# A change to a kernel

A Trainium2 kernel in raw Bass. Each change is traced through the code before it is run; then its result is given, and at the end why.

## The inputs

From the reference program:

~~~python
kernel_name = 'mk_prb_d1_jaxref_r8_e9d5bd'
_drawn_inputs = setup_inputs
def setup_inputs(seed: int=0):
    np.random.seed(seed)
    _w = jnp.asarray
    def _L0_attn_setup():
        import jax, jax.numpy as jnp
        import numpy as np
        EMB, KDIM, B, S = (128, 64, 8, 256)
        key = jax.random.key(seed)
        kx, kq, kk, kv1, kv2 = jax.random.split(key, 5)
        def xavier(k, shape):
            fan_in, fan_out = shape
            lim = (6.0 / (fan_in + fan_out)) ** 0.5
            return jax.random.uniform(k, shape, jnp.float32, -lim, lim)
        return {'x': jax.random.normal(kx, (B, S, EMB), jnp.float32), 'w_q': xavier(kq, (EMB, KDIM)), 'w_k': xavier(kk, (EMB, KDIM)), 'w_v1': xavier(kv1, (EMB, KDIM)), 'w_v2': xavier(kv2, (KDIM, EMB))}
    _L0_attn_in = _L0_attn_setup()
    def _L0_ffn_setup():
        import jax, jax.numpy as jnp
        import numpy as np
        E = 16
        H = 128
        F = 256
        TOP_K = 1
        B, S = (2, 128)
        key = jax.random.key(seed)
        ks = jax.random.split(key, 7)
        s = 0.02
        return {'hidden_states': jax.random.normal(ks[0], (B, S, H), jnp.float32), 'w_router': jax.random.normal(ks[1], (E, H), jnp.float32) * s, 'gate_up_proj': jax.random.normal(ks[2], (E, H, 2 * F), jnp.float32) * s, 'down_proj': jax.random.normal(ks[3], (E, F, H), jnp.float32) * s, 'w_gate': jax.random.normal(ks[4], (F, H), jnp.float32) * s, 'w_up': jax.random.normal(ks[5], (F, H), jnp.float32) * s, 'w_down': jax.random.normal(ks[6], (H, F), jnp.float32) * s}
    _L0_ffn_in = _L0_ffn_setup()
    _d = {'L0_attn_x': _L0_attn_in['x'], 'L0_attn_w_q': _L0_attn_in['w_q'], 'L0_attn_w_k': _L0_attn_in['w_k'], 'L0_attn_w_v1': _L0_attn_in['w_v1'], 'L0_attn_w_v2': _L0_attn_in['w_v2'], 'L0_ffn_w_router': _L0_ffn_in['w_router'], 'L0_ffn_gate_up_proj': _L0_ffn_in['gate_up_proj'], 'L0_ffn_down_proj': _L0_ffn_in['down_proj'], 'L0_ffn_w_gate': _L0_ffn_in['w_gate'], 'L0_ffn_w_up': _L0_ffn_in['w_up'], 'L0_ffn_w_down': _L0_ffn_in['w_down']}
    _x0 = _d['L0_attn_x']
    _d['L0_attn_x'] = jax.random.normal(jax.random.fold_in(jax.random.key(seed), 1), (4, 1024, 128), dtype=_x0.dtype)
    del _x0
    return _d
def setup_inputs(seed=0):
    import zlib
    import numpy as np
    out = dict(_drawn_inputs(seed))
    spreads = {}
    factors = {'L0_ffn_w_router': 8.0,
     'L0_ffn_gate_up_proj': 8.0,
     'L0_ffn_down_proj': 8.0,
     'L0_ffn_w_gate': 6.961,
     'L0_ffn_w_up': 6.905,
     'L0_ffn_w_down': 6.879}
    for name, (base, spread) in spreads.items():
        noise = np.random.default_rng([zlib.crc32(name.encode()), seed]).standard_normal(out[name].shape)
        drawn = base * np.exp(spread * noise) if base else spread * noise
        out[name] = jnp.asarray(drawn.astype(out[name].dtype))
    for name, factor in factors.items():
        out[name] = (out[name] * factor).astype(out[name].dtype)
    return out
~~~

## The kernel

This version passes the check below. Parts that the changes do not touch are left out, as marked.

~~~python
from contextlib import ExitStack
import numpy as np
import concourse.bass as bass
import concourse.mybir as mybir
from concourse.alu_op_type import AluOpType as ALU
ACT = mybir.ActivationFunctionType
AX = mybir.AxisListType
F32 = mybir.dt.float32
F32R = mybir.dt.float32r
BF16 = mybir.dt.bfloat16
I32 = mybir.dt.int32
U32 = mybir.dt.uint32
U16 = mybir.dt.uint16
P = 128
GT = 4
GC = GT * P
EPS = 1e-5
MASKED = -3.0e38
NO_TOKEN = 1 << 20
def build(nc, x, w_small, w_gate_up, w_down, scratch, y_rows, out):
    B, S, EMB = x.shape
    NT = B * S // P
    NG = NT // GT
    BT = S // P
    BG = BT // GT
    NE, FE = w_down.shape[1], w_down.shape[2]
    KD = 64
    FC = FE // P
    NS = scratch.shape[0] // P
    NP = NS // 2
    ROW = P + 1
    VR = P + NE
    EB = NE // B
# ... lines 34 to 39 left out
    WS = V20 + P
    assert w_small.shape[1] == WS
    STEPS = GT + 2 * GT
    with ExitStack() as ctx:
        top = [(nc.sbuf_base + 31) // 32 * 32]
        def size(shape, dt):
            n = 2 if dt in (BF16, U16) else 4
            for d in shape[1:]:
                n *= d
            return (n + 31) // 32 * 32
        def sb(name, shape, dt=F32):
            t = nc.alloc_sbuf_tensor_at(name, shape, dt, offset=top[0])
            top[0] += size(shape, dt)
            return t
        def overlay(start, parts):
            got = []
            for name, shape, dt in parts:
                got.append(nc.alloc_sbuf_tensor_at(name, shape, dt, offset=start))
                start += size(shape, dt)
            return got, start
        res = sb("res", [P, NT, P])
        expert_out = nc.alloc_sbuf_tensor_at("expert_out", [P, NT, P], F32, offset=top[0])
        rows = sb("rows", [P, NT, ROW])
        qk_all = sb("qk_all", [P, NT * P])
        vr_all = sb("vr_all", [P, NT, VR])
        weh = sb("weh", [P, NE, 2 * FE], F32R)
        we_raw = nc.alloc_sbuf_tensor_at("we_raw", [P, NE, 2 * FE], F32, offset=top[0])
        wel = sb("wel", [P, NE, 2 * FE], F32R)
        wed = sb("wed", [P, NE, FE])
        identf = sb("identf", [P, P])
        identb = sb("identb", [P, P], BF16)
        causal = sb("causal", [P, P], BF16)
        before = sb("before", [P, P], BF16)
# ... lines 73 to 96 left out
        att_start = top[0]
# ... lines 98 to 100 left out
        a, a_end = overlay(top[0], [(f"xn{u}", [P, GT, P], F32) for u in range(2)]
                           + [(f"xth{u}", [P, GC], F32R) for u in range(2)]
                           + [(f"xtl{u}", [P, GC], F32R) for u in range(2)]
                           + [(f"sg{c}", [P, GC], F32) for c in range(FC)]
                           + [(f"h{c}", [P, GC], F32) for c in range(FC)]
                           + [("hot_eq", [P, BT, NE], F32), ("hot_sel", [P, BT, NE], F32),
                              ("hot_first", [P, BT], F32), ("xt", [P, GC], F32)])
        (xn, xth, xtl, sg, h), (hot_eq, hot_sel, hot_first, xt) = [a[2 * n:2 * n + 2] for n in range(5)], a[10:]
        c, c_end = overlay(att_start, [(f"prob{i}", [P, (i + 1) * P], F32) for i in range(BT)]
                           + [(f"pt{n}", [P, GC], F32) for n in range(2)])
        prob, pt = c[:BT], c[BT:]
        (rt_slots, rt_over, rt_small), b_end = overlay(c_end, [
            ("rt_slots", [P, NE, NT], F32), ("rt_over", [1, NS, NE], F32), ("rt_small", [P, 4, NE], F32)])
        d, d_end = overlay(att_start, [(f"xeh{q}", [P, 2, P], F32R) for q in range(2)]
                           + [(f"xel{q}", [P, 2, P], F32R) for q in range(2)]
                           + [(f"esg{q}", [P, 2, FE], F32) for q in range(2)]
                           + [(f"eh{q}", [P, 2, FE], F32) for q in range(2)]
                           + [(f"eht{q}", [P, 2, FC, P], F32) for q in range(2)]
                           + [(f"y{q}", [P, 2, P], F32) for q in range(NY)])
        (xeh, xel, esg, eh, eht), y = [d[2 * n:2 * n + 2] for n in range(5)], d[10:]
        assert max(a_end, b_end, d_end) <= nc.sbuf_usable_end, (a_end, b_end, d_end, nc.sbuf_usable_end)
        def psum(name, cols):
            return ctx.enter_context(nc.psum_tensor(name, [P, cols], F32))
        big = [psum(f"big{n}", 2 * GC) for n in range(2)]
        mid = [psum(f"mid{n}", GC) for n in range(2)]
        acc = [psum(f"acc{n}", GC) for n in range(2)]
        def sem(name, n=None):
            if n is None:
                return ctx.enter_context(nc.semaphore(name))
            return [ctx.enter_context(nc.semaphore(f"{name}{i}")) for i in range(n)]
# ... lines 131 to 156 left out
        rden_ready, att_added, out_written = sem("rden_ready"), sem("att_added", 2), sem("out_written")
        xe_loaded, ids_kept = sem("xe_loaded", 2), sem("ids_kept")
        xet_done, xeh_ready, xel_ready = sem("xet_done"), sem("xeh_ready"), sem("xel_ready")
        egu_done, esg_ready, eh_ready = sem("egu_done"), sem("esg_ready"), sem("eh_ready")
        eht_done, eht_ready = sem("eht_done"), sem("eht_ready")
        ey_done, y_ready, y_sent = sem("ey_done"), sem("y_ready"), sem("y_sent", NY)
        y_back, y_summed = sem("y_back", 2 * B), sem("y_summed")
# ... lines 164 to 168 left out
        block = ctx.enter_context(nc.Block())
        def flat(ap):
            return ap.rearrange("p a b -> p (a b)")
        def spread(ap, n):
            return ap[:, :, None].to_broadcast([ap.shape[0], ap.shape[1], n])
        def repeat(ap, n):
            return ap[:, None, :].to_broadcast([ap.shape[0], n, ap.shape[1]])
        def phase_a(eng, step):
            step(0, True)
            with eng.Fori(1, B - 1) as b:
                step(b, True)
            step(B - 1, False)
        def phase_c(eng, first_half, second_half, routing=None):
            first_half(0, True)
            if routing:
                routing()
            with eng.Fori(1, B) as b:
                second_half(b - 1, b)
                first_half(b, False)
            second_half(B - 1, None)
        def phase_d(eng, step):
            for p in range(10):
                step(p, p % 2, (p - 2) // NY)
            with eng.Fori(0, (NP - 12) // 6) as i:
                for k in range(6):
                    step(6 * i + 10 + k, k % 2, 6 // NY * i + (8 + k) // NY, (8 + k) % NY)
            for p in range(NP - 2, NP + 2):
                step(p, p % 2, (p - 2) // NY)
        def live(p, loop):
            return loop or 0 <= p < NP
        SENT = [sum(used_tiles for used_tiles in ([2] * (NP - 1) + [1])[r::NY]) for r in range(NY)]
        def used(p):
            return 1 if isinstance(p, int) and p == NP - 1 else 2
        @block.sync
        def _(sp):
            def load_x(b):
                sp.dma_start(res[:, b * BT:(b + 1) * BT, :], x_tiles[:, b * BT:(b + 1) * BT, :]
                             ).then_inc(x_loaded[b], 16)
            def load_x_group(u):
                t = slice(u * GT, (u + 1) * GT)
                sp.dma_start(res[:, t, :], x_tiles[:, t, :]).then_inc(x_group_loaded[u], 16)
            for u in range(2):
                load_x_group(u)
# ... lines 212 to 222 left out
            def load_raw(col):
                for half in range(2):
                    at_half = slice(half * KD, (half + 1) * KD)
                    sp.dma_start(q_raw[at_half, :], qk_all[0:KD, bass.ds(col, S)]).then_inc(raw_ready, 16)
                    sp.dma_start(k_raw[at_half, :], qk_all[KD:P, bass.ds(col, S)]
                                 ).then_inc(raw_ready, 16)
            def store(t):
                sp.dma_start(out_tiles[:, bass.ds(t, GT), :], res[:, bass.ds(t, GT), :]).then_inc(out_written, 16)
            for u in range(2):
                sp.wait_ge(qk_kept[u], FIRST + 1)
# ... lines 233 to 244 left out
            def load_rows(first_slot, q):
                sp.dma_start(xe[q][:, :, :],
                             scratch[bass.ds(first_slot, 2 * P), :].rearrange("(v p) r -> p v r", p=P)
                             ).then_inc(xe_loaded[q], 16)
# ... lines 249 to 253 left out
            with sp.Fori(2, NP // 2) as i:
                first_slot = [sp.snap((2 * i + q) * 2 * P) for q in range(2)]
                used = [sp.snap(2 * i + q - 1) for q in range(2)]
                for q in range(2):
                    sp.wait_ge(xet_done, used[q])
                    sp.wait_ge(ids_kept, used[q])
                    load_rows(first_slot[q], q)
            for r in range(NY):
                sp.wait_ge(y_sent[r], 16 * SENT[r])
            for g in range(BG * B):
                t = slice(g * GT, (g + 1) * GT)
                sp.dma_start(expert_out[:, t, :], y_tiles[:, t, :]).then_inc(y_back[g], 16)
            for g in range(BG * B):
                sp.wait_ge(y_summed, g + 1)
                store(g * GT)
            sp.wait_ge(out_written, 16 * B * BG)
            sp.wait_ge(scratch_blank, 16)
        @block.gpsimd
        def _(pool):
            for s in primed:
                pool.sem_inc(s, FIRST)
            pool.memset(identf[:, :], 0.0).then_inc(const_step, 1)
            pool.memset(minus_half[:, :], -0.5).then_inc(const_made, 1)
            pool.wait_ge(const_step, 1)
            pool.affine_select(out=identf[:, :], in_=identf[:, :], compare_op=ALU.not_equal, fill=1.0, base=0,
                               pattern=[[-1, P]], channel_multiplier=1).then_inc(const_made, 1)
            def rsqrt(b, u):
                first_batch = isinstance(b, int) and b == 0
                t = slice(u * GT, (u + 1) * GT)
                if first_batch or u == 0:
                    pool.wait_ge(var_ready, u + 1 if first_batch else b + 2)
                pool.tensor_tensor(rstd[:, t], var[:, t], minus_half[:, :], ALU.pow).then_inc(rstd_ready, 1)
            pool.wait_ge(const_made, 2)
# ... lines 287 to 311 left out
            def scaled_rows(b, u):
                t = bass.ds((2 * b + u) * GT, GT)
                pool.wait_ge(score_ready, 2 * b + u + 1)
                pool.tensor_tensor(rows[:, t, 0:P], xn[u][:, :, :], spread(score[:, t], P), ALU.mult
                                   ).then_inc(rows_kept[u], 1)
# ... lines 317 to 322 left out
            def step(b, more):
                scaled_rows(b, 0)
                if more:
                    for u in range(2):
                        rsqrt(b + 1, u)
                weights_lo(b, 0)
                scaled_rows(b, 1)
                for k in range(1, EB if more else EB - 1):
                    weights_lo(b, k)
# ... lines 332 to 340 left out
                                        rows[:, t, :], None).then_inc(row_sent[t % FLY], 16)
            weights_lo(B - 1, EB - 1)
            for p in range(NP):
                pool.wait_ge(ids_kept, p + 1)
                pool.wait_ge(y_ready, p + 1)
                for t in range(2 * p, 2 * p + used(p)):
                    pool.indirect_dma_start(y_rows, bass.IndirectOffsetOnAxis(ap=ids[:, t:t + 1], axis=0),
                                            y[p % NY][:, t % 2, :], None, bounds_check=NT * P - 1,
                                            oob_is_err=False).then_inc(y_sent[p % NY], 16)
        @block.vector
        def _(dve):
            mean_e, m2_e, mean_o, m2_o = (stats[:, :, i] for i in (1, 2, 4, 5))
            def ln_tiles(b, u):
                if u is None:
                    return slice(0, BT), b * (BT + 6) + 6
                return slice(u * GT, (u + 1) * GT), u * (GT + 6)
            def statistics(b, tiles):
                if not (isinstance(b, int) and b == 0):
                    dve.wait_ge(rstd_ready, 2 * b)
# ... lines 360 to 362 left out
            def statistics_2(b, u=None):
                t, n0 = ln_tiles(b, u)
                dve.wait_ge(ln_step, n0 + (BT if u is None else GT))
                dve.tensor_tensor(total[:, t], mean_e[:, t], mean_o[:, t], ALU.add).then_inc(ln_step, 1)
                dve.tensor_tensor(diff[:, t], mean_e[:, t], mean_o[:, t], ALU.subtract).then_inc(ln_step, 1)
                dve.tensor_tensor(m2[:, t], m2_e[:, t], m2_o[:, t], ALU.add).then_inc(ln_step, 1)
            def statistics_3(b, u=None):
                t, n0 = ln_tiles(b, u)
                dve.wait_ge(ln_step, n0 + (BT if u is None else GT) + 3)
                if u is None:
                    dve.wait_ge(xn_ready[1], b * GT)
                dve.tensor_scalar(mean[:, t], total[:, t], 0.5, None, ALU.mult).then_inc(ln_step, 1)
                dve.tensor_tensor(sq[:, t], diff[:, t], diff[:, t], ALU.mult).then_inc(ln_step, 1)
            def statistics_4(b, u=None):
                t, n0 = ln_tiles(b, u)
                dve.wait_ge(ln_step, n0 + (BT if u is None else GT) + 5)
                dve.scalar_tensor_tensor(out=both[:, t], in0=sq[:, t], scalar=P / 4, in1=m2[:, t], op0=ALU.mult,
                                         op1=ALU.add).then_inc(ln_step, 1)
            def statistics_5(b, u=None):
                t, n0 = ln_tiles(b, u)
                dve.wait_ge(ln_step, n0 + (BT if u is None else GT) + 6)
                dve.tensor_scalar(var[:, t], both[:, t], 1.0 / P, EPS, ALU.mult, ALU.add).then_inc(var_ready, 1)
            def normalize(b, u):
                t0 = (2 * b + u) * GT
# ... lines 387 to 393 left out
            def xt_lo(b, u):
                dve.wait_ge(xth_ready[u], b + 1)
                dve.tensor_tensor(xtl[u][:, :], xt[:, :], xth[u][:, :].bitcast(F32), ALU.subtract
                                  ).then_inc(xtl_ready[u], 1)
            def hidden(b, u, c):
                g = 2 * b + u
                dve.wait_ge(sg_ready[c], g + 1)
                dve.wait_ge(ffn_done, FIRST + g)
                dve.tensor_tensor(h[c][:, :], sg[c][:, :], big[c][:, GC:2 * GC], ALU.mult).then_inc(h_ready[c], 1)
            def add_shared(b, u):
                g = 2 * b + u
                dve.wait_ge(ffn_done, FIRST + g + 1)
                r = flat(res[:, bass.ds(g * GT, GT), :])
                dve.tensor_tensor(r, acc[u][:, :], r, ALU.add).then_inc(shared_added[u], 1)
            def top_logit(b, u):
                g = 2 * b + u
                dve.wait_ge(vr_kept[u], FIRST + 2 * b + 2)
                dve.tensor_reduce(highest[:, bass.ds(g * GT, GT)], vr_all[:, bass.ds(g * GT, GT), P:VR], AX.X,
                                  ALU.max).then_inc(top_ready, 1)
            def to_score(b, u):
                s = score[:, bass.ds((2 * b + u) * GT, GT)]
                dve.wait_ge(tanh_ready, 2 * b + u + 1)
                dve.tensor_scalar(s, s, 0.5, 0.5, ALU.mult, ALU.add).then_inc(score_ready, 1)
# ... lines 417 to 433 left out
            def group_statistics(u):
                dve.wait_ge(x_group_loaded[u], 16)
                statistics(0, range(u * GT, (u + 1) * GT))
                for part in (statistics_2, statistics_3, statistics_4, statistics_5):
                    part(0, u)
# ... lines 439 to 447 left out
            def step(b, more):
                if not (isinstance(b, int) and b == 0):
                    add_shared(b - 1, 1)
                else:
                    normalize(0, 1)
                top_logit(b, 0)
                if more:
                    statistics(b + 1, range(BT // 2))
                hidden(b, 0, 0)
                if more:
                    statistics(b + 1, range(BT // 2, BT - 2))
                xt_lo(b, 1)
                to_score(b, 0)
                hidden(b, 0, 1)
                if more:
                    statistics(b + 1, range(BT - 2, BT))
                    for part in (statistics_2, statistics_3, statistics_4, statistics_5):
                        part(b + 1)
                top_logit(b, 1)
                if not more:
                    split_q_lo(0, 0)
                    split_k(0, 0)
                add_shared(b, 0)
                to_score(b, 1)
                if more:
                    normalize(b + 1, 0)
                choose(b, 0)
                hidden(b, 1, 0)
                choose(b, 1)
                if more:
                    xt_lo(b + 1, 0)
                choose(b, 2)
                if more:
                    hidden(b, 1, 1)
                    choose(b, 3)
                else:
                    choose(b, 3)
                    hidden(b, 1, 1)
                if more:
                    normalize(b + 1, 1)
                if isinstance(b, int) and b == 0:
                    for n in range(2, B):
                        dve.wait_ge(x_loaded[n], 16)
# ... lines 491 to 505 left out
            def sum_tiles():
                dve.wait_ge(onehot_ready, B)
                dve.tensor_tensor_scan(flat(upto_tile[:, :, :]), flat(same_expert[:, :, :]), flat(onehot[:, :, :]),
                                       0.0, ALU.mult, ALU.add).then_inc(tiles_summed, 1)
            padded, ends, starts, rounded = (rt_small[:, n, :] for n in range(4))
            def place_experts():
# ... lines 512 to 514 left out
                dve.wait_ge(starts_step, 1)
                dve.tensor_scalar(padded, rounded, -ROUND, None, ALU.add).then_inc(starts_step, 1)
                dve.wait_ge(starts_step, 2)
                dve.tensor_tensor_scan(ends, ones_e[:, :], padded, 0.0, ALU.mult, ALU.add).then_inc(starts_step, 1)
                dve.wait_ge(starts_step, 3)
                dve.tensor_tensor(starts, ends, padded, ALU.subtract).then_inc(starts_step, 1)
            def place_tokens():
                dve.wait_ge(starts_step, 4)
                dve.tensor_tensor(rt_slots[:, :, :], mid[0][:, :].rearrange("p (e t) -> p e t", t=NT),
                                  spread(starts, NT), ALU.add).then_inc(ranks_used, 1)
                dve.wait_ge(ranks_used, 1)
                dve.tensor_tensor(rt_slots[:, :, :], rt_slots[:, :, :], onehot[:, :, :], ALU.mult
# ... lines 527 to 530 left out
            def name_experts():
                dve.tensor_tensor(rt_over[:, :, :], spread(slot_first[:, :], NE), repeat(ends[0:1, :], NS), ALU.is_ge
                                  ).then_inc(table_step, 1)
                dve.wait_ge(table_step, 1)
                dve.tensor_reduce(tile_expert[:, :], rt_over[:, :, :], AX.X, ALU.add).then_inc(table_step, 1)
                dve.wait_ge(table_step, 2)
                dve.tensor_scalar(tile_expert[:, :], tile_expert[:, :], float(NE - 1), None, ALU.min
                                  ).then_inc(table_step, 1)
                dve.wait_ge(table_step, 3)
                pairs = tile_expert[:, :].rearrange("p (n v) -> p n v", v=2)
                dve.scalar_tensor_tensor(out=pair_code[:, 2:2 + NP], in0=pairs[:, :, 1], scalar=float(1 << CODE),
                                         in1=pairs[:, :, 0], op0=ALU.mult, op1=ALU.add).then_inc(table_step, 1)
                dve.wait_ge(table_step, 4)
                dve.scalar_tensor_tensor(out=step_experts[:, :], in0=pair_code[:, 0:NP + 2],
                                         scalar=float(1 << 2 * CODE), in1=pair_code[:, 2:NP + 4], op0=ALU.mult,
                                         op1=ALU.add).then_inc(experts_ready, 1)
            def row_max(b, i):
                dve.wait_ge(s_done, FIRST + b * BT + i + 1)
                dve.tensor_reduce(negmax[:, i:i + 1], big[i % 2][:, 0:(i + 1) * P], AX.X, ALU.max,
                                  negate=True).then_inc(max_ready, 1)
            def sums(b):
                dve.wait_ge(exp_done, FIRST + b * BT + BT)
                for g in range(BG):
                    dve.wait_ge(att_added[g], FIRST + b)
                dve.reciprocal(rden[:, :], den[:, :]).then_inc(rden_ready, 1)
            def add_attention(b, g):
                dve.wait_ge(rden_ready, FIRST + b + 1)
                dve.wait_ge(pv_done, FIRST + b * STEPS + (STEPS if g else GT))
                for t in range(GT):
                    r = flat(res[:, bass.ds(b * BT + g * GT + t, 1), :])
                    last = dve.scalar_tensor_tensor(
                        out=r, in0=acc[g][:, t * P:(t + 1) * P], scalar=rden[:, g * GT + t:g * GT + t + 1],
                        in1=r, op0=ALU.mult, op1=ALU.add)
                last.then_inc(att_added[g], 1)
            def first_half(b, first):
                if first:
                    sum_tiles()
                    for i in range(BT - 2):
                        row_max(b, i)
                        if i == 1:
                            split_k(0, 1)
                            split_q_lo(0, 1)
                            add_shared(B - 1, 1)
                            place_experts()
                            place_tokens()
                        if i == 3:
                            name_experts()
                row_max(b, BT - 2)
                row_max(b, BT - 1)
                if not first:
                    add_attention(b - 1, 1)
            def second_half(b, following):
                sums(b)
                if following is None:
                    add_attention(b, 0)
                    return
                split_k(following, 0)
                split_q_lo(following, 0)
                add_attention(b, 0)
                row_max(following, 0)
                split_q_lo(following, 1)
                row_max(following, 1)
                split_k(following, 1)
                for i in range(2, BT - 2):
                    row_max(following, i)
            phase_c(dve, first_half, second_half)
            def step(p, q, sent=None, r=None):
                loop = r is not None
                if live(p - 1, loop):
                    dve.wait_ge(eht_done, p)
                    dve.wait_ge(ey_done, max(p - 2, 0) if not loop else p - 2)
                    n = used(p - 1)
                    dve.tensor_copy(eht[1 - q][:, 0:n, :, :].rearrange("p v c t -> p (v c t)"),
                                    mid[1][:, 0:n * FC * P]).then_inc(eht_ready, 1)
                if live(p, loop):
                    dve.wait_ge(esg_ready, p + 1)
                    n = used(p)
                    dve.tensor_tensor(eh[q][:, 0:n, :], esg[q][:, 0:n, :],
                                      big[q][:, :].rearrange("p (v f) -> p v f", v=2)[:, 0:n, FE:2 * FE],
                                      ALU.mult).then_inc(eh_ready, 1)
                if live(p + 2, loop):
                    rows_lo(p + 2, q)
            def rows_lo(p, q):
                dve.wait_ge(xeh_ready, p + 1)
                n = used(p)
                dve.tensor_tensor(flat(xel[q][:, 0:n, :]), mid[0][:, 0:n * P],
                                  flat(xeh[q][:, 0:n, :]).bitcast(F32), ALU.subtract).then_inc(xel_ready, 1)
                dve.tensor_copy(ids[:, bass.ds(2 * p, 2)], xe[q][:, :, P].bitcast(U32)).then_inc(ids_kept, 1)
            rows_lo(0, 0)
            add_attention(B - 1, 1)
            rows_lo(1, 1)
            phase_d(dve, step)
            for g in range(BG * B):
                t = slice(g * GT, (g + 1) * GT)
                dve.wait_ge(att_added[g % BG], FIRST + B)
                dve.wait_ge(y_back[g], 16)
                dve.tensor_tensor(flat(res[:, t, :]), flat(res[:, t, :]), flat(expert_out[:, t, :]), ALU.add
                                  ).then_inc(y_summed, 1)
        @block.scalar
        def _(act):
            def keep_xt(b, u):
                act.wait_ge(xt_done[u], FIRST + b + 1)
                if not (isinstance(b, int) and b == 0 and u == 0):
                    act.wait_ge(vr_done[1 - u], b + u)
                    act.wait_ge(xtl_ready[1 - u], b + u)
                act.copy(xt[:, :], acc[u][:, :]).then_inc(xt_kept[u], 1)
                act.wait_ge(xt_kept[u], b + 1)
                act.wait_ge(gu_done[1], 2 * b + u - 1) if not (isinstance(b, int) and b == 0) else None
                act.copy(xth[u][:, :], xt[:, :]).then_inc(xth_ready[u], 1)
            def keep(b, u):
                g = 2 * b + u
                act.wait_ge(vr_done[u], b + 1)
                act.copy(vr_all[:, bass.ds(g * GT, GT - 1), :],
                         mid[0][:, 0:(GT - 1) * VR].rearrange("p (t n) -> p t n", n=VR)).then_inc(vr_kept[u], 1)
                act.copy(flat(vr_all[:, bass.ds(g * GT + GT - 1, 1), :]), acc[u][:, 0:VR]).then_inc(vr_kept[u], 1)
                act.wait_ge(qk_done[u], b + 1)
                act.copy(qk_all[:, bass.ds(g * GC, GC)], mid[1][:, :]).then_inc(qk_kept[u], 1)
            def gate(b, u, c):
                g = 2 * b + u
                act.wait_ge(gu_done[c], g + 1)
                act.wait_ge(h_ready[c], FIRST + g)
                act.activation(sg[c][:, :], big[c][:, 0:GC], ACT.Silu).then_inc(sg_ready[c], 1)
            def score_tanh(b, u):
                t = bass.ds((2 * b + u) * GT, GT)
                act.wait_ge(top_ready, 2 * b + u + 1)
                act.activation(score[:, t], highest[:, t], ACT.Tanh, scale=0.5).then_inc(tanh_ready, 1)
            def weights_hi(b, k):
                e = EB * b + k
                act.copy(flat(weh[:, bass.ds(e, 1), :]), flat(we_raw[:, bass.ds(e, 1), :])).then_inc(weh_ready, 1)
            def step(b, more):
                keep(b, 0)
                score_tanh(b, 0)
                gate(b, 0, 0)
                keep_xt(b, 1)
                gate(b, 0, 1)
                if not more:
                    split_q_hi(0, 0)
                if isinstance(b, int):
                    act.wait_ge(we_loaded[b], 16)
                weights_hi(b, 0)
                keep(b, 1)
                score_tanh(b, 1)
                weights_hi(b, 1)
                gate(b, 1, 0)
                if more:
                    keep_xt(b + 1, 0)
                weights_hi(b, 2)
                gate(b, 1, 1)
                if more:
                    weights_hi(b, 3)
                if isinstance(b, int) and b == 0:
                    for n in range(1, B - 1):
                        act.wait_ge(we_loaded[n], 16)
            def split_q_hi(b, half):
                cols = slice(half * S // 2, (half + 1) * S // 2)
                act.wait_ge(raw_ready, 64 * b + 64)
                act.wait_ge(s_done, FIRST + b * BT)
                act.mul(q_hl[:, cols], q_raw[:, cols], float(KD) ** -0.5).then_inc(q_hi_ready, 1)
            def load_table(function):
                act.activation(table_use[:, :], minus_half[:, 0:1], function)
            act.wait_ge(const_made, 1)
# ... lines 692 to 698 left out
            def exp(b, i):
                act.wait_ge(max_ready, b * BT + i + 1)
                if not (isinstance(b, int) and b == 0):
                    act.wait_ge(pt_done, FIRST + (b - 1) * STEPS + (i if i < GT else GT + i) + 1)
                act.wait_ge(rden_ready, FIRST + b)
                act.activation(prob[i][:, 0:(i + 1) * P], big[i % 2][:, 0:(i + 1) * P], ACT.Exp,
                               bias=negmax[:, i:i + 1], accum_out=den[:, i:i + 1]).then_inc(exp_done, 1)
            def keep_pt(b, n):
                _, c0 = block_of(n)
                act.wait_ge(pt_done, FIRST + b * STEPS + n + 1)
                act.wait_ge(pv_done, FIRST + b * STEPS + max(n - 1, 0))
                act.copy(pt[n % 2][:, c0:GC], mid[n % 2][:, c0:GC]).then_inc(pt_ready, 1)
            def first_half(b, first):
                if first:
                    for i in range(2):
                        exp(b, i)
                    split_q_hi(0, 1)
                    exp(b, 2)
                    for u in range(2):
                        act.wait_ge(shared_added[u], FIRST + B)
                        act.wait_ge(rows_kept[u], FIRST + B)
                    exp(b, 3)
                    keep_pt(b, 0)
                    for n in range(1, GT):
                        exp(b, GT + n - 1)
                        keep_pt(b, n)
                    exp(b, BT - 1)
                    weights_hi(B - 1, EB - 1)
                else:
                    keep_pt(b, 0)
                    exp(b, BT - 2)
                    keep_pt(b, 1)
                    keep_pt(b, 2)
                    exp(b, BT - 1)
                    keep_pt(b, 3)
                keep_pt(b, GT)
            def second_half(b, following):
                if following is not None:
                    split_q_hi(following, 0)
                else:
                    load_table(ACT.Silu)
                for n in range(GT + 1, STEPS):
                    keep_pt(b, n)
                    if following is not None and n > GT + 1:
                        exp(following, n - GT - 2)
                        if n == GT + 2:
                            split_q_hi(following, 1)
            phase_c(act, first_half, second_half)
            def step(p, q, sent, r=None):
                loop = r is not None
                if live(p - 2, loop):
                    act.wait_ge(ey_done, p - 1)
                    r = r if loop else (p - 2) % NY
                    if loop or sent:
                        act.wait_ge(y_sent[r], 32 * sent)
                    n = used(p - 2)
                    act.copy(flat(y[r][:, 0:n, :]), acc[q][:, 0:n * P]).then_inc(y_ready, 1)
                if live(p, loop):
                    n = used(p)
                    act.wait_ge(egu_done, 2 * p + n)
                    act.wait_ge(eh_ready, max(p - 1, 0) if not loop else p - 1)
                    act.activation(esg[q][:, 0:n, :], big[q][:, :].rearrange("p (v f) -> p v f", v=2)[:, 0:n, 0:FE],
                                   ACT.Silu).then_inc(esg_ready, 1)
                if live(p + 2, loop):
                    rows_hi(p + 2, q)
            def rows_hi(p, q):
                act.wait_ge(xet_done, p + 1)
                n = used(p)
                act.copy(flat(xeh[q][:, 0:n, :]), mid[0][:, 0:n * P]).then_inc(xeh_ready, 1)
            for q in range(2):
                rows_hi(q, q)
            phase_d(act, step)
        @block.tensor
        def _(pe):
            def product(dst, weights, moving):
                (wh, wl), (mh, ml) = weights, moving
                pe.matmul(dst, wh, mh, start=True, stop=False)
                pe.matmul(dst, wh, ml, start=False, stop=False)
                return pe.matmul(dst, wl, mh, start=False, stop=True)
            def small(a0, a1):
                return wsh[:, a0 - QK0:a1 - QK0], wsl[:, a0 - QK0:a1 - QK0]
            def warm_up(n):
                for _ in range(n):
                    pe.transpose(mid[0][:, 0:P], identf[:, :], identf[:, :])
# ... lines 783 to 817 left out
            def step(b, more):
                project_x(b, 0)
                if not (isinstance(b, int) and b == 0):
                    down(b - 1, 1)
                gate_up(b, 0, 0)
                transpose_x(b, 1)
                gate_up(b, 0, 1)
                project_x(b, 1)
                down(b, 0)
                gate_up(b, 1, 0)
                if more:
                    transpose_x(b + 1, 0)
                gate_up(b, 1, 1)
# ... lines 831 to 848 left out
            def transpose_rows(p, q):
                pe.wait_ge(xe_loaded[q], 8 * (p - q) + 16)
                pe.wait_ge(xel_ready, p)
                for v in range(used(p)):
                    last = pe.transpose(mid[0][:, v * P:(v + 1) * P], xe[q][:, v, 0:P], identf[:, :])
                last.then_inc(xet_done, 1)
            def scores(b, i):
                if i % GT == 0:
                    pe.wait_ge(q_lo_ready, 2 * b + i // GT + 1)
                    pe.wait_ge(k_lo_ready, FIRST + 2 * b + i // GT + 1)
                if isinstance(b, int) and b == 0 and i < 2:
                    pe.wait_ge(h_ready[i], FIRST + 2 * B)
                pe.wait_ge(exp_done, FIRST + b * BT + max(i - 1, 0))
                q = q_hl[:, i * P:(i + 1) * P]
                for k0 in range(0, (i + 1) * P, GC):
                    k1 = min(k0 + GC, (i + 1) * P)
                    dst = big[i % 2][:, k0:k1]
                    pe.matmul(dst, q, k_hi[:, k0:k1], start=True, stop=False)
                    if k1 == (i + 1) * P:
                        pe.matmul(big[i % 2][:, i * P:k1], identb[:, :], causal[:, :], start=False, stop=False)
                    last = pe.matmul(dst, q, k_lo[:, k0:k1], start=False, stop=True)
                last.then_inc(s_done, 1)
            def transposes(b, n):
                kb, c0 = block_of(n)
                g = 0 if n < GT else 1
                pe.wait_ge(exp_done, FIRST + b * BT + (g + 1) * GT)
                pe.wait_ge(pt_ready, FIRST + b * STEPS + max(n - 1, 0))
                for r in range(c0 // P, GT):
                    last = pe.transpose(mid[n % 2][:, r * P:(r + 1) * P],
                                        prob[g * GT + r][:, kb * P:(kb + 1) * P], identf[:, :])
                last.then_inc(pt_done, 1)
            def weigh(b, n):
                kb, c0 = block_of(n)
                g = 0 if n < GT else 1
                if kb == 0:
                    pe.wait_ge(att_added[g], FIRST + b)
                pe.wait_ge(pt_ready, FIRST + b * STEPS + n + 1)
                v = flat(vr_all[:, bass.ds(b * BT + kb, 1), 0:P])
                for r in range(c0 // P, GT):
                    cols = slice(r * P, (r + 1) * P)
                    last = pe.matmul(acc[g][:, cols], pt[n % 2][:, cols], v, start=kb == 0 and r == 0,
                                     stop=True, skip_group_check=True)
                last.then_inc(pv_done, 1)
            def first_half(b, first):
                if first:
                    for i in range(GT):
                        scores(b, i)
                        if i == 0:
                            rank()
                        if i == 1:
                            down(B - 1, 1)
                    scores(b, GT)
                    pe.wait_ge(ranks_used, 1)
                    transposes(b, 0)
                else:
                    transposes(b, 0)
                    scores(b, BT - 1)
                for n in range(GT):
                    if first and n + 1 < GT:
                        scores(b, GT + n + 1)
                    if first and n == GT - 1:
                        weigh(b, n)
                        warm_up(12)
                        transposes(b, n + 1)
                    else:
                        transposes(b, n + 1)
                        weigh(b, n)
            def second_half(b, following):
                for n in range(GT, STEPS):
                    if n + 1 < STEPS:
                        transposes(b, n + 1)
                    if following is None and n == STEPS - 2:
                        pe.wait_ge(pt_ready, FIRST + b * STEPS + n + 1)
                        transpose_rows(0, 0)
                    if following is not None and n > GT + 1:
                        scores(following, n - GT - 1)
                    weigh(b, n)
                    if following is not None and n == GT + 1:
                        scores(following, 0)
            phase_c(pe, first_half, second_half)
            words = step_experts[0:1, :].bitcast(I32)
            word = [None]
            def experts(p, q):
                if q == 0:
                    word[0] = pe.value_load(words[0:1, bass.ds(p // 2, 1)])
                e = [pe.snap((word[0] >> (4 * q + n) * CODE) & (NE - 1)) for n in range(4)]
                return e[:2], e[2:]
            def gate_up(p, q, v, e, loop):
                if v == 0:
                    pe.wait_ge(xel_ready, p + 1)
                    pe.wait_ge(eh_ready, p - 1 if loop else max(p - 1, 0))
                w = [flat(m[:, bass.ds(e[v], 1), :]) for m in (weh, wel)]
                product(big[q][:, v * GC:(v + 1) * GC], (xeh[q][:, v, :], xel[q][:, v, :]), w
                        ).then_inc(egu_done, 1)
            def transpose_hidden(p, q):
                pe.wait_ge(eh_ready, p + 1)
                pe.wait_ge(eht_ready, p)
                for v in range(used(p)):
                    for c in range(FC):
                        n = v * FC + c
                        last = pe.transpose(mid[1][:, n * P:(n + 1) * P], eh[q][:, v, c * P:(c + 1) * P],
                                            identf[:, :])
                last.then_inc(eht_done, 1)
            def down(p, q, e):
                pe.wait_ge(eht_ready, p + 1)
                pe.wait_ge(y_ready, p)
                if isinstance(p, int) and p < 2:
                    pe.wait_ge(att_added[q], FIRST + B)
                for v in range(used(p)):
                    for c in range(FC):
                        last = pe.matmul(acc[q][:, v * P:(v + 1) * P], eht[q][:, v, c, :],
                                         flat(wed[:, bass.ds(e[v], 1), c * P:(c + 1) * P]), start=c == 0,
                                         stop=c == FC - 1)
                last.then_inc(ey_done, 1)
            def step(p, q, sent=None, r=None):
                loop = r is not None
                e, e_before = experts(p, q)
                if live(p, loop):
                    for v in range(used(p)):
                        gate_up(p, q, v, e, loop)
                if live(p - 2, loop):
                    down(p - 2, q, e_before)
                if live(p - 1, loop):
                    transpose_hidden(p - 1, 1 - q)
                if live(p + 2, loop):
                    transpose_rows(p + 2, q)
            pe.wait_ge(wel_ready, NE)
            pe.wait_ge(wed_loaded, 16)
            pe.wait_ge(experts_ready, 1)
            transpose_rows(1, 1)
            phase_d(pe, step)
CONSTS = 12
ROUND = float(1 << 30)
CODE = 4
NY = 3
FLY = 4
FIRST = 1
def block_of(n):
    kb = n if n < GT else n - GT
    return kb, (kb if n < GT else max(kb - GT, 0)) * P
def kernel(L0_attn_x, L0_attn_w_q, L0_attn_w_k, L0_attn_w_v1, L0_attn_w_v2, L0_ffn_w_router,
# ... lines 990 to 993 left out
    F = L0_ffn_w_down.shape[1]
    E = L0_ffn_down_proj.shape[0]
# ... lines 996 to 1007 left out
    args = [nc.dram_tensor(n, a.shape, F32, kind="ExternalInput").ap() for n, a in arrays.items()]
    scratch = nc.dram_tensor("scratch", (slot_tiles * P, P + 1), F32, kind="Internal").ap()
    y_rows = nc.dram_tensor("y_rows", (n_tokens, P), F32, kind="Internal").ap()
    out = nc.dram_tensor("out", x.shape, F32, kind="ExternalOutput").ap()
# ... lines 1012 to 1014 left out
~~~

## The check

Each version is built for the chip and then run in the instruction-level simulator with its race detector on. The run must end, and the outputs must be finite and agree with the reference within bounds. A version can fail by a data race, a semaphore race, a deadlock, NaN or inf, wrong values, a read of memory that it has not written, or a refusal by the build. The simulator fills memory that was never written with NaN and refuses most reads of bytes that still belong to an earlier tile.

## Change 1, to the kernel above

~~~diff
--- before.py
+++ after.py
@@ -59,7 +59,9 @@
             return got, start
         res = sb("res", [P, NT, P])
         expert_out = nc.alloc_sbuf_tensor_at("expert_out", [P, NT, P], F32, offset=top[0])
+        rows_start = top[0]
         rows = sb("rows", [P, NT, ROW])
+        rows_end = top[0]
         qk_all = sb("qk_all", [P, NT * P])
         vr_all = sb("vr_all", [P, NT, VR])
         weh = sb("weh", [P, NE, 2 * FE], F32R)
@@ -111,14 +113,15 @@
         prob, pt = c[:BT], c[BT:]
         (rt_slots, rt_over, rt_small), b_end = overlay(c_end, [
             ("rt_slots", [P, NE, NT], F32), ("rt_over", [1, NS, NE], F32), ("rt_small", [P, 4, NE], F32)])
-        d, d_end = overlay(att_start, [(f"xeh{q}", [P, 2, P], F32R) for q in range(2)]
+        d, d_end = overlay(rows_start, [(f"xeh{q}", [P, 2, P], F32R) for q in range(2)]
                            + [(f"xel{q}", [P, 2, P], F32R) for q in range(2)]
                            + [(f"esg{q}", [P, 2, FE], F32) for q in range(2)]
                            + [(f"eh{q}", [P, 2, FE], F32) for q in range(2)]
-                           + [(f"eht{q}", [P, 2, FC, P], F32) for q in range(2)]
-                           + [(f"y{q}", [P, 2, P], F32) for q in range(NY)])
-        (xeh, xel, esg, eh, eht), y = [d[2 * n:2 * n + 2] for n in range(5)], d[10:]
-        assert max(a_end, b_end, d_end) <= nc.sbuf_usable_end, (a_end, b_end, d_end, nc.sbuf_usable_end)
+                           + [(f"eht{q}", [P, 2, FC, P], F32) for q in range(2)])
+        xeh, xel, esg, eh, eht = [d[2 * n:2 * n + 2] for n in range(5)]
+        y, y_end = overlay(c_end, [(f"y{q}", [P, 2, P], F32) for q in range(NY)])
+        assert d_end <= rows_end
+        assert max(a_end, b_end, y_end) <= nc.sbuf_usable_end, (a_end, b_end, y_end, nc.sbuf_usable_end)
         def psum(name, cols):
             return ctx.enter_context(nc.psum_tensor(name, [P, cols], F32))
         big = [psum(f"big{n}", 2 * GC) for n in range(2)]
@@ -178,13 +181,14 @@
             with eng.Fori(1, B - 1) as b:
                 step(b, True)
             step(B - 1, False)
-        def phase_c(eng, first_half, second_half, routing=None):
+        def phase_c(eng, first_half, second_half):
             first_half(0, True)
-            if routing:
-                routing()
-            with eng.Fori(1, B) as b:
+            with eng.Fori(1, B - 1) as b:
                 second_half(b - 1, b)
                 first_half(b, False)
+            second_half(B - 2, B - 1)
+        def phase_e(eng, first_half, second_half):
+            first_half(B - 1, False)
             second_half(B - 1, None)
         def phase_d(eng, step):
             for p in range(10):
@@ -260,12 +264,16 @@
                     load_rows(first_slot[q], q)
             for r in range(NY):
                 sp.wait_ge(y_sent[r], 16 * SENT[r])
+            sp.wait_ge(ey_done, NP)
             for g in range(BG * B):
                 t = slice(g * GT, (g + 1) * GT)
                 sp.dma_start(expert_out[:, t, :], y_tiles[:, t, :]).then_inc(y_back[g], 16)
-            for g in range(BG * B):
+            for g in range(BG * (B - 1)):
                 sp.wait_ge(y_summed, g + 1)
                 store(g * GT)
+            for g in range(BG):
+                sp.wait_ge(att_added[g], FIRST + B)
+                store((B - 1) * BT + g * GT)
             sp.wait_ge(out_written, 16 * B * BG)
             sp.wait_ge(scratch_blank, 16)
         @block.gpsimd
@@ -347,6 +355,12 @@
                     pool.indirect_dma_start(y_rows, bass.IndirectOffsetOnAxis(ap=ids[:, t:t + 1], axis=0),
                                             y[p % NY][:, t % 2, :], None, bounds_check=NT * P - 1,
                                             oob_is_err=False).then_inc(y_sent[p % NY], 16)
+            for g in range(BG * B):
+                t = slice(g * GT, (g + 1) * GT)
+                pool.wait_ge(att_added[g % BG], FIRST + B - 1)
+                pool.wait_ge(y_back[g], 16)
+                pool.tensor_tensor(flat(res[:, t, :]), flat(res[:, t, :]), flat(expert_out[:, t, :]), ALU.add
+                                   ).then_inc(y_summed, 1)
         @block.vector
         def _(dve):
             mean_e, m2_e, mean_o, m2_o = (stats[:, :, i] for i in (1, 2, 4, 5))
@@ -554,6 +568,8 @@
                     dve.wait_ge(att_added[g], FIRST + b)
                 dve.reciprocal(rden[:, :], den[:, :]).then_inc(rden_ready, 1)
             def add_attention(b, g):
+                if isinstance(b, int) and b == B - 1:
+                    dve.wait_ge(y_summed, b * BG + g + 1)
                 dve.wait_ge(rden_ready, FIRST + b + 1)
                 dve.wait_ge(pv_done, FIRST + b * STEPS + (STEPS if g else GT))
                 for t in range(GT):
@@ -577,7 +593,7 @@
                             name_experts()
                 row_max(b, BT - 2)
                 row_max(b, BT - 1)
-                if not first:
+                if not first and not (isinstance(b, int) and b == B - 1):
                     add_attention(b - 1, 1)
             def second_half(b, following):
                 sums(b)
@@ -617,15 +633,11 @@
                                   flat(xeh[q][:, 0:n, :]).bitcast(F32), ALU.subtract).then_inc(xel_ready, 1)
                 dve.tensor_copy(ids[:, bass.ds(2 * p, 2)], xe[q][:, :, P].bitcast(U32)).then_inc(ids_kept, 1)
             rows_lo(0, 0)
-            add_attention(B - 1, 1)
+            add_attention(B - 2, 1)
             rows_lo(1, 1)
             phase_d(dve, step)
-            for g in range(BG * B):
-                t = slice(g * GT, (g + 1) * GT)
-                dve.wait_ge(att_added[g % BG], FIRST + B)
-                dve.wait_ge(y_back[g], 16)
-                dve.tensor_tensor(flat(res[:, t, :]), flat(res[:, t, :]), flat(expert_out[:, t, :]), ALU.add
-                                  ).then_inc(y_summed, 1)
+            phase_e(dve, first_half, second_half)
+            add_attention(B - 1, 1)
         @block.scalar
         def _(act):
             def keep_xt(b, u):
@@ -735,8 +747,6 @@
             def second_half(b, following):
                 if following is not None:
                     split_q_hi(following, 0)
-                else:
-                    load_table(ACT.Silu)
                 for n in range(GT + 1, STEPS):
                     keep_pt(b, n)
                     if following is not None and n > GT + 1:
@@ -744,6 +754,7 @@
                         if n == GT + 2:
                             split_q_hi(following, 1)
             phase_c(act, first_half, second_half)
+            load_table(ACT.Silu)
             def step(p, q, sent, r=None):
                 loop = r is not None
                 if live(p - 2, loop):
@@ -768,6 +779,7 @@
             for q in range(2):
                 rows_hi(q, q)
             phase_d(act, step)
+            phase_e(act, first_half, second_half)
         @block.tensor
         def _(pe):
             def product(dst, weights, moving):
@@ -858,6 +870,8 @@
                     pe.wait_ge(k_lo_ready, FIRST + 2 * b + i // GT + 1)
                 if isinstance(b, int) and b == 0 and i < 2:
                     pe.wait_ge(h_ready[i], FIRST + 2 * B)
+                if isinstance(b, int) and b == B - 1 and i >= BT - 2:
+                    pe.wait_ge(eh_ready, NP + 1 - BT + i)
                 pe.wait_ge(exp_done, FIRST + b * BT + max(i - 1, 0))
                 q = q_hl[:, i * P:(i + 1) * P]
                 for k0 in range(0, (i + 1) * P, GC):
@@ -873,6 +887,10 @@
                 g = 0 if n < GT else 1
                 pe.wait_ge(exp_done, FIRST + b * BT + (g + 1) * GT)
                 pe.wait_ge(pt_ready, FIRST + b * STEPS + max(n - 1, 0))
+                if isinstance(b, int) and b == B - 1 and n == 0:
+                    pe.wait_ge(xel_ready, NP)
+                if isinstance(b, int) and b == B - 1 and n == 1:
+                    pe.wait_ge(eht_ready, NP)
                 for r in range(c0 // P, GT):
                     last = pe.transpose(mid[n % 2][:, r * P:(r + 1) * P],
                                         prob[g * GT + r][:, kb * P:(kb + 1) * P], identf[:, :])
@@ -882,6 +900,8 @@
                 g = 0 if n < GT else 1
                 if kb == 0:
                     pe.wait_ge(att_added[g], FIRST + b)
+                    if isinstance(b, int) and b == B - 1:
+                        pe.wait_ge(y_ready, NP - 1 + g)
                 pe.wait_ge(pt_ready, FIRST + b * STEPS + n + 1)
                 v = flat(vr_all[:, bass.ds(b * BT + kb, 1), 0:P])
                 for r in range(c0 // P, GT):
@@ -917,7 +937,7 @@
                 for n in range(GT, STEPS):
                     if n + 1 < STEPS:
                         transposes(b, n + 1)
-                    if following is None and n == STEPS - 2:
+                    if isinstance(b, int) and b == B - 2 and n == STEPS - 2:
                         pe.wait_ge(pt_ready, FIRST + b * STEPS + n + 1)
                         transpose_rows(0, 0)
                     if following is not None and n > GT + 1:
@@ -953,7 +973,7 @@
                 pe.wait_ge(eht_ready, p + 1)
                 pe.wait_ge(y_ready, p)
                 if isinstance(p, int) and p < 2:
-                    pe.wait_ge(att_added[q], FIRST + B)
+                    pe.wait_ge(att_added[q], FIRST + B - 1)
                 for v in range(used(p)):
                     for c in range(FC):
                         last = pe.matmul(acc[q][:, v * P:(v + 1) * P], eht[q][:, v, c, :],
@@ -977,6 +997,7 @@
             pe.wait_ge(experts_ready, 1)
             transpose_rows(1, 1)
             phase_d(pe, step)
+            phase_e(pe, first_half, second_half)
 CONSTS = 12
 ROUND = float(1 << 30)
 CODE = 4
~~~

### Trace

1. The hunks in order:
- `rows_start`/`rows_end` are recorded around `rows`.
- xeh, xel, esg, eh and eht move from `att_start` to `rows_start`, while y0..y2 move to `c_end`, with new asserts.
- `phase_c` now loops b over 1..B-2, then calls `second_half(B - 2, B - 1)`. The new `phase_e` runs `first_half(B - 1, False)` and `second_half(B - 1, None)`.
- SP waits `ey_done` >= NP before loading `expert_out`. It stores the last batch on `att_added`.
- The gpsimd queue takes over the final `res += expert_out`, with `y_summed`.
- The vector queue adds a `y_summed` wait for batch B-1, skips one `add_attention`, calls `add_attention(B - 2, 1)` before the experts, and runs `phase_e` after them.
- The scalar queue moves `load_table(ACT.Silu)` and appends `phase_e`.
- The tensor queue adds waits in `scores` (`eh_ready`), `transposes` (`xel_ready`, `eht_ready`) and `weigh` (`y_ready`). It also moves `transpose_rows(0, 0)` to batch B-2, lowers a wait in `down`, and appends `phase_e`.

2. Sizes. x is (4, 1024, 128), so B=4, NT=32, BT=8, BG=2, NE=16, FE=256, FC=2 and STEPS = 4 + 8 = 12. NS comes from an omitted line. 32 tiles plus up to 15 partly filled expert tiles make 47, and `used` gives the last pair one tile, which fits NP=24. The loop then covers p = 10..21, and the tail covers 22..25, which agrees with `range(NP - 2, NP + 2)`.

3. Does the moved overlay fit in `rows`? xeh 2·1024, xel 2·1024, esg 2·2048, eh 2·2048 and eht 2·2048 total 16384 B. `rows` is 32·129·4 = 16512 B, so `assert d_end <= rows_end` holds. y takes 3·1024 = 3072 B from `c_end`. The rt overlay from the same start takes 2048 + 48·16·4 + 256 = 5376 B, so `b_end` is above `y_end` and the old maximum is not raised.

4. Can xeh be written while `rows` is still being sent? The scalar queue writes xeh after `xet_done` >= 1, and that transpose waits for `xe_loaded`, a load from `scratch`. The SP waits in front of the first load are in left-out lines, so the `row_sent` wait cannot be quoted. No finding rests on it.

5. Can `expert_out` overwrite live expert buffers, since both start at `rows_start`? SP waits `ey_done` >= NP. The last `down` follows every gate_up and hidden transpose on the tensor queue, whose matmuls complete in program order by the Trainium skill's TensorE page. The vector reads of esg and xeh are covered because `eh_ready` and `xel_ready` are waited on by that same queue. This closes.

6. y over rt_slots and rt_over: y[0] is first written after `ey_done` >= 1. That follows `pe.wait_ge(experts_ready, 1)`, incremented at the end of `name_experts`, later than `place_tokens` in vector order. The visible table uses are over by then.

7. The gpsimd add has SBUF float32 operands only, so it is legal for that engine. For the last batch it waits on `att_added` >= FIRST + 3 = 4, the count after batches 0..2. The vector queue then waits `y_summed` >= 2·3 + g + 1, which orders the two writers of `res`.

8. The tensor queue's new wait in `scores` fires for b == 3 and i >= 6. Where is `scores(3, 6)` issued? In `second_half`, n runs 4..11, with `if following is not None and n > GT + 1: scores(following, n - GT - 1)`. At n=5 the last line issues score 0. At n=6 score 1 follows, at n=10 score 5, and at n=11 score 11 - 4 - 1 = 6. Only score 7 is in `first_half`, by `scores(b, BT - 1)`.

9. The calls for a middle trip: the loop gives b=1 and b=2 as registers, so `isinstance(b, int)` is false and no new wait appears. Then comes `second_half(B - 2, B - 1)` with following = 3, a Python int. This call is still inside `phase_c`, before `phase_d(pe, step)`. At n=11 it issues `scores(3, 6)` with `pe.wait_ge(eh_ready, NP + 1 - BT + i)` = 24 + 1 - 8 + 6 = 23, that is NP - 1.

10. Who can raise `eh_ready` to 23 by then? The only increment printed is in the vector `step`: `ALU.mult).then_inc(eh_ready, 1)`, one per pair. It waits `esg_ready` >= p + 1. The scalar queue gives that after `egu_done` >= 2p + n, and `egu_done` is incremented only by the tensor queue's expert `gate_up`, inside `phase_d`. Could priming help? Priming gives FIRST = 1, and the `eh_ready` waits carry no FIRST offset; one count would not reach 23 in any case.

11. Can the tensor queue pass the blocked wait? The TensorE page allows weight loads to be pulled ahead, but matmuls stay in program order. The expert matmuls come after `scores(3, 6)`, after `weigh(2, 11)` and after the rest of `phase_c`. They are never reached.

12. The other queues then stop too. The vector queue completes `row_max(3, 5)`, may run `rows_lo(0, 0)`, and then stops in `add_attention(B - 2, 1)` at `pv_done` >= 1 + 24 + 12 = 37, since `weigh(2, 11)` comes after the blocked score. The scalar queue can keep its first expert rows, then waits for `xet_done` >= 2, which needs `transpose_rows(1, 1)`, behind the same block. SP waits on later `xet_done` counts.

13. Remaining places. `scores(3, 7)` with `eh_ready` >= 24 sits in `phase_e`, after the experts, where the count is reachable. `transposes(3, 0)` and `transposes(3, 1)` wait for `xel_ready` and `eht_ready` >= 24 there too. `weigh` waits for `y_ready` >= 23 + g, also reachable. Only the i = 6 wait is issued too early. Were that wait absent, `gate_up` would overwrite big[0] while score 6 waits for its exp in `phase_e`; this is where the wait and the issue order disagree.

14. Weighing. The cycle is fixed in the printed code: the tensor queue waits for 23 counts of `eh_ready`, whose producer needs matmuls later on that same queue. It holds on every schedule. No earlier race or build refusal was found in the printed lines. The forecast is a hang at `scores(3, 6)`, in the tail of `phase_c`.

Verdict before the run: it deadlocks (chance of passing: 3 in 100).

### Result

The version deadlocked.

~~~text
DeadlockException: Deadlock detected!
simulate(): machine quiescent with 15 timeline(s) still parked — deadlock:
  Core 0: PE waits for DVE, DVE waits for PE.
  The program has branches, so an instruction said to be still to come may never run.
  Core 0: PE is stuck at I-3406 (EventSemaphore, just before kernel.py:880): eh_ready (Sem194) is 0 and must be >= 23. DVE I-1542 (TensorTensor, kernel.py:624) would add 1, but co
~~~

## Trying a fix

Steps 8 to 10 found this fault. In the cut message, PE waits for `eh_ready` >= 23 at 0, which is `NP + 1 - BT + i` at i = 6; DVE would add 1. The score has to be issued in `phase_e`, where its exp already stands, with its wait kept.

~~~diff
--- before.py
+++ after.py
@@ -922,4 +922,6 @@
                     transposes(b, 0)
                 else:
+                    if isinstance(b, int) and b == B - 1:
+                        scores(b, BT - 2)
                     transposes(b, 0)
                     scores(b, BT - 1)
@@ -941,5 +943,6 @@
                         pe.wait_ge(pt_ready, FIRST + b * STEPS + n + 1)
                         transpose_rows(0, 0)
-                    if following is not None and n > GT + 1:
+                    held_back = isinstance(following, int) and following == B - 1 and n == STEPS - 1
+                    if following is not None and n > GT + 1 and not held_back:
                         scores(following, n - GT - 1)
                     weigh(b, n)
~~~

Score 6 of batch 3 now follows every expert product, so 23 counts of `eh_ready` can arrive and `big[0]` is free. Its `s_done` count keeps its place before score 7, and `row_max(3, 6)` and its exp are both in `phase_e`. Scores 0 to 5 are used up before the experts. The risk is a hidden race around buffers or SP waits in left-out lines; the printed counts all close, so a pass is likelier than not. Chance of passing: 77 in 100.

The patched version passed the check.

The pass confirms that with score 6 moved the counts close, and the simulator reported no race around the omitted lines that the forecast named as a risk; the patched version was not run on a chip. The patch cures the fault: the `eh_ready` wait stays, and the rest of the change stands. It gives up only the overlap of score 6 with the tail of `phase_c`.

## Why change 1 failed

The rule comes from the code: a wait may not stand ahead, on its own queue, of work that its producer needs. Before the change the last batch's scores and their exps all came ahead of `phase_d`, so `big[0]` was free for the experts and score 6 needed no wait on them. A chip would hang too; the Trainium skill's page on debugging hangs lists unsatisfiable semaphore waits as a cause.

The trace in hindsight. The forecast was right, by the true cause. Steps 8 to 11 decided it. Recounted and holding: 16384 of 16512 B and 5376 against 3072 B in step 3, and 37 in step 12. NP = 24 in step 2 rested on an omitted line; the wait's 23 settles it. Step 10's doubt about priming is settled by the count of 0. Step 4 was left open on left-out lines; the patched version keeps that overlay and passes. Step 13's account of the wait being absent was not run.

To carry over. When a peeled last batch is moved behind another phase, list every instruction of it that software pipelining still issues from the previous batch's code, and check that each new wait's producer does not need later work on the waiting queue.
